# A change to a kernel

A Trainium2 kernel in raw Bass. Each change is traced through the code before it is run; then its result is given, and at the end why.

## The inputs

The reference program's inputs, by name, type and shape:

~~~text
x: float32 [128, 128, 128]
adj: float32 [128, 128]
L0_gnn_Wg0: float32 [128, 128]
L0_gnn_bg0: float32 [128]
L0_gnn_Wg1: float32 [128, 128]
L0_gnn_bg1: float32 [128]
L0_gnn_Wih: float32 [4, 512, 128]
L0_gnn_Whh: float32 [4, 512, 128]
L0_gnn_bih: float32 [4, 512]
L0_gnn_bhh: float32 [4, 512]
L1_gnn_W: float32 [128, 384]
L2_gnn_W1: float32 [256, 128]
L2_gnn_b1: float32 [256]
L2_gnn_g1: float32 [256]
L2_gnn_be1: float32 [256]
L2_gnn_W2: float32 [128, 256]
L2_gnn_b2: float32 [128]
L2_gnn_g2: float32 [128]
L2_gnn_be2: float32 [128]
L3_gnn_W: float32 [3, 128, 128]
L3_gnn_bias: float32 [128]
~~~

## The kernel

This version passes the check below. Parts that the changes do not touch are left out, as marked.

~~~python
from contextlib import ExitStack
import concourse.bass as bass
from concourse import mybir
ALU = mybir.AluOpType
ACT = mybir.ActivationFunctionType
AX = mybir.AxisListType
F32 = mybir.dt.float32
F32R = mybir.dt.float32r
BF16 = mybir.dt.bfloat16
P = 128
EPS = 1e-5
MASKED = -1e30
LANES = 3
LB = 8
LC = LB * P
HALF = LC // 2
GB = 4
GC = GB * P
# ... lines 19 to 22 left out
I, F, G, O = range(4)
# ... lines 24 to 161 left out
def wait_if(eng, sem, value):
    if not (isinstance(value, int) and value <= 0):
        eng.wait_ge(sem, value)
def gnn_stack(nc, x_sbd, adj, adjT, Wg0, bg0, Wg1, bg1, WihT, WhhT, bih, bhh, Wqkv, W1T, b1, g1, be1,
              W2T, b2, g2, be2, W3, bias3, out_tbd):
    B = x_sbd.shape[1]
    UNITS = B // LB
    GROUPS = B // GB
# ... lines 170 to 179 left out
        for at, (what, n, unit) in enumerate(order):
            do(at, what, n, unit, unit % LANES, unit // LANES)
    def groups(eng, order, do, pairs=2):
        for head in range(2 * pairs):
            for what, part, late in order:
                if head >= late:
                    do(what, part, head - late, (head - late) % 2)
        with eng.Fori(pairs, GROUPS // 2) as i:
            for head in range(2):
                for what, part, late in order:
                    do(what, part, i * 2 + (head - late), (head - late) % 2)
        for head in range(GROUPS, GROUPS + max(late for _, _, late in order)):
# ... lines 192 to 197 stand in the diff
            return ctx.enter_context(nc.sbuf_tensor(name, [P, cols], dt))
        def sem(name):
            return ctx.enter_context(nc.semaphore(name))
        def lane_sems(name):
            return [sem(f"{name}_{s}") for s in range(LANES)]
        banks = ctx.enter_context(nc.psum_tensor("banks", [P, 8, 512], F32))
        xs_all = sb("x_all", B * P)
        consts = sb("consts", 1024)
        mask = sb("mask", GC, BF16)
        ident_bf = sb("ident_bf", P, BF16)
        class Area:
            def __init__(self, whole, at=0):
                self.whole, self.at = whole, at
            def take(self, cols):
                self.at += cols
                assert self.at <= self.whole.shape[1], (self.at, self.whole.shape)
                return self.whole[:, self.at - cols:self.at]
        def pair(pool, cols):
            return (pool.take(cols), pool.take(cols))
        def cut(hl, a, b):
            return (hl[0][:, a:b], hl[1][:, a:b])
        c = Area(consts)
# ... lines 220 to 223 left out
        minus_half = c.take(2 * LB)
        bn_cols = c.take(16)
        bn_work = c.take(32)
# ... lines 227 to 233 stand in the diff
        early = ExitStack()
        r = Area(early.enter_context(nc.sbuf_tensor("early_rounded", [P, LANES * 4 * LC + 2 * (7 * 4 + 3) * P + 4 * P],
                                                    F32R)))
        order = list(range(1, LANES)) + [0]
        mid_h = {lane: (pair(r, LC), pair(r, LC)) for lane in order}
# ... lines 239 to 241 left out
        wih_r = pair(r, SKIPS * 4 * P)
# ... lines 243 to 247 left out
        x_in = [f.take(LC) for _ in range(LANES)]
        h_f = [f.take(LC) for _ in range(LANES)]
        gate_all = [f.take(4 * HALF) for _ in range(LANES)]
        gate_f = [[g[:, j * HALF:(j + 1) * HALF] for j in range(4)] for g in gate_all]
        cell_f = [f.take(HALF) for _ in range(LANES)]
        hs_f = [g[O] for g in gate_f]
        w = Area(xs_all)
        raw = {"ih": w.take(SKIPS * 4 * P), "hh": w.take((SKIPS - 1) * 4 * P), "g0": w.take(P), "g1": w.take(P),
               "adjT": w.take(P), "qkv": w.take(3 * P), "adj": w.take(P), "bg0": w.take(P),
# ... lines 257 to 276 stand in the diff
        kd_r = [pair(rm, HEADS * GC) for _ in range(2)]
        fm = Area(mid.enter_context(nc.sbuf_tensor("attention_scratch", [P, 18 * GC], F32)))
        xg = fm.take(GC)
        prob = [fm.take(HEADS * P) for _ in range(GB)]
        probT = [fm.take(HEADS * P) for _ in range(GB)]
        vals = [fm.take(GB * HEADS * VW) for _ in range(2)]
# ... lines 283 to 299 stand in the diff
        ident_zero, ident_one = sem("ident_zero"), sem("ident_one")
        weights_hi, weights_lo = sem("weights_hi"), sem("weights_lo")
# ... lines 302 to 318 left out
        variances, rstds = lane_sems("variances"), lane_sems("rstds")
        x1_kept = lane_sems("x1_kept")
        def mm3(pe, out, wt, mv, start=True, stop=True):
            pe.matmul(out, wt[0], mv[0], start=start, stop=False)
            pe.matmul(out, wt[1], mv[0], start=False, stop=False)
            return pe.matmul(out, wt[0], mv[1], start=False, stop=stop)
        def each_batch(ap):
            return ap.unsqueeze(1).broadcast_to([P, LB // 2, P])
        def f32(ap):
            return ap.bitcast(F32)
        def by_batch(ap, n):
            return ap.rearrange("q (b t) -> q b t", b=n)
# ... lines 331 to 338 left out
        def windows(ap, step):
            p, t, half, nw, _ = step
# ... lines 341 to 358 left out
        def ln_cols(s, nb):
            t = small[s]
            st = t[:, 0:6 * nb].rearrange("q (b k) -> q b k", k=6)
            rest = [t[:, 6 * LB + j * LB:6 * LB + j * LB + nb] for j in range(6)]
            return st, rest
        def ln_statistics(dve, y, s, nb, work, base, done, negate=False):
            st, (d, m2, q, mean, var, _) = ln_cols(s, nb)
            for b in range(nb):
                ins = nc.vector.bn_stats(st[:, b, :], y[:, b * P:(b + 1) * P])
            ins.then_inc(work, 1)
            dve.wait_ge(work, base + 1)
            nc.vector.tensor_tensor(d, st[:, :, 1], st[:, :, 4], ALU.subtract)
            nc.vector.scalar_tensor_tensor(out=m2, in0=st[:, :, 2], scalar=P * EPS, in1=st[:, :, 5],
                                           op0=ALU.add, op1=ALU.add).then_inc(work, 1)
            dve.wait_ge(work, base + 2)
            nc.vector.scalar_tensor_tensor(out=q, in0=d, scalar=0.25, in1=d, op0=ALU.mult, op1=ALU.mult)
            nc.vector.scalar_tensor_tensor(out=mean, in0=d, scalar=-0.5 if negate else 0.5, in1=st[:, :, 4],
                                           op0=ALU.mult, op1=ALU.subtract if negate else ALU.add).then_inc(work, 1)
            dve.wait_ge(work, base + 3)
            nc.vector.scalar_tensor_tensor(out=var, in0=m2, scalar=1.0 / P, in1=q,
                                           op0=ALU.mult, op1=ALU.add).then_inc(done, 1)
        def ln_moments(pool, s, nb, work, base, done):
# ... lines 381 to 383 left out
            nc.gpsimd.tensor_tensor(m2, st[:, :, 2], st[:, :, 5], ALU.add).then_inc(work, 1)
            pool.wait_ge(work, base + 2)
            nc.gpsimd.tensor_tensor(half, d, minus_half[:, 0:nb], ALU.mult)
            nc.gpsimd.tensor_scalar(m2, m2, 1.0 / P, EPS, ALU.mult, ALU.add).then_inc(work, 1)
            pool.wait_ge(work, base + 3)
            nc.gpsimd.tensor_tensor(q, half, half, ALU.mult)
            nc.gpsimd.tensor_tensor(mean, st[:, :, 4], half, ALU.subtract).then_inc(work, 1)
            pool.wait_ge(work, base + 4)
            nc.gpsimd.tensor_tensor(var, m2, q, ALU.add).then_inc(done, 1)
        def ln_sums(y, s, nb):
            st, _ = ln_cols(s, nb)
            for b in range(nb):
                ins = nc.vector.bn_stats(st[:, b, :], y[:, b * P:(b + 1) * P])
            return ins
        def ln_rstd(s, nb):
            _, (_, _, _, _, var, rstd) = ln_cols(s, nb)
            return nc.gpsimd.tensor_tensor(rstd, var, minus_half[:, 0:nb], ALU.pow)
        def ln_apply(dst, y, s, nb):
            _, (_, _, _, mean, _, rstd) = ln_cols(s, nb)
            for b in range(nb):
# ... lines 404 to 409 stand in the diff
        v_sums, v_kept, v_ones, k_zeros, k0_zeros = (sem("v_sums"), sem("v_kept"), sem("v_ones"), sem("k_zeros"),
                                                    sem("k0_zeros"))
        scores, row_max, shifted, exps = sem("scores"), sem("row_max"), sem("shifted"), sem("exps")
        prob_turned, probT_kept, attended = sem("prob_turned"), sem("probT_kept"), sem("attended")
        y_sums = sem("y_sums")
# ... lines 415 to 421 stand in the diff
        late_hi, late_lo = sem("late_hi"), sem("late_lo")
        x2_hi, x2_lo, agg_sums, agg_kept, agg_hi, agg_lo = (sem("x2_hi"), sem("x2_lo"), sem("agg_sums"),
                                                            sem("agg_kept"), sem("agg_hi"), sem("agg_lo"))
        w1_sums, bn1_done = sem("w1_sums"), sem("bn1_done")
# ... lines 426 to 437 stand in the diff
        def key_block(ap, h):
            return ap.rearrange("q (b h j) -> q b h j", b=GB, h=HEADS)[h * DH:(h + 1) * DH, :, h, :]
        def xcols(g, n=GC):
            if isinstance(g, int):
# ... lines 442 to 447 left out
        def _(sp):
            def load(dst, src, sem=weights_in):
                sp.dma_start(dst, src).then_inc(sem, 16)
# ... lines 451 to 456 left out
            def do(at_event, what, n, unit, lane, rr):
                if what == "load":
                    wait_if(sp, norm_work[lane], rr * 5 - 3)
                    sp.dma_start(by_batch(x_in[lane], LB), x_sbd[:, batches_of(unit), :])\
                      .then_inc(x_loaded[lane], 16)
            cycles(ORDER, do)
            for lane in range(1, LANES):
                sp.wait_ge(x1_kept[lane], units_of(lane))
            for dst, src in ((raw2["w1"], W1T), (raw2["w2"], W2T), (raw2["w3"], W3), (nadj, adj), (nadjT, adjT)):
                sp.dma_start(dst, src).then_inc(late_weights_in, 16)
            sp.dma_start(out_bias, bias3.unsqueeze(1)).then_inc(late_weights_in, 16)
            for j, v in enumerate((b1, g1, be1)):
                sp.dma_start(bn_cols[:, 2 * j:2 * j + 2], v).then_inc(late_weights_in, 16)
            for j, v in enumerate((b2, g2, be2)):
                sp.dma_start(bn_cols[:, 6 + j:7 + j], v.unsqueeze(1)).then_inc(late_weights_in, 16)
            def rows(g):
                return slice(g * GB, g * GB + GB) if isinstance(g, int) else bass.ds(g * GB, GB)
            def put_away(g):
                sp.wait_ge(x2_kept, g + 1)
                sp.dma_start(x2_away[:, rows(g), :], by_batch(x2_f, GB)).then_inc(x2_stored, 16)
            put_away(0)
            with sp.Fori(1, GROUPS) as g:
                put_away(g)
            def fetch(g, u):
# ... lines 481 to 487 stand in the diff
                sp.dma_start(out_tbd[:, rows(g), :], by_batch(o_f[u], GB)).then_inc(out_stored[u], 16)
            for g in range(3):
                fetch(g, g % 2)
            with sp.Fori(0, GROUPS // 2 - 2) as i:
                for u in range(2):
                    fetch(i * 2 + (u + 3), (u + 1) % 2)
                    put(i * 2 + u, u)
            fetch(GROUPS - 1, 1)
            for g in range(GROUPS - 4, GROUPS):
                put(g, g % 2)
            for u in range(2):
                sp.wait_ge(out_stored[u], 16 * (GROUPS // 2))
        LATE = 5 + 1 + 6
        @block.gpsimd
        def _(pool):
            nc.gpsimd.memset(ident, 0.0).then_inc(ident_zero, 1)
            nc.gpsimd.memset(minus_half, -0.5).then_inc(pow_ready, 1)
# ... lines 505 to 510 left out
            for n, (name, (hi, lo)) in enumerate(splits[:3]):
                pool.wait_ge(weights_hi, n + 1)
                nc.gpsimd.tensor_tensor(lo, raw[name], f32(hi), ALU.subtract).then_inc(weights_lo, 1)
            pool.wait_ge(pow_ready, 1)
            ORDER = order_of(POOL_ORDER)
            def do(at_event, what, n, unit, lane, rr):
                if what == "split":
                    pool.wait_ge(x_hi[lane], rr + 1)
                    nc.gpsimd.tensor_tensor(x_r[lane][1], x_in[lane], f32(x_r[lane][0]), ALU.subtract)\
                      .then_inc(x_lo[lane], 1)
                if what == "cast":
                    src, dst, view = state_parts(n, lane)
                    pool.wait_ge(states[lane], rr * NSTEP + n + 1)
                    nc.gpsimd.tensor_copy(view(dst[0]), view(src)).then_inc(states_hi[lane], 1)
                if what == "statistics":
                    pool.wait_ge(variances[lane], rr + 1)
                    ln_rstd(lane, LB).then_inc(rstds[lane], 1)
# ... lines 528 to 534 left out
            def do(what, part, g, place):
                if what == "copy":
                    wait_if(pool, x_turned, g)
                    nc.gpsimd.tensor_copy(xg, xcols(g)).then_inc(xg_copied, 1)
                    if isinstance(g, int) and g == 0:
                        prepare()
                    if isinstance(g, int) and g == 1:
                        split_late_weights()
                if what == "rstd":
                    ln_moments(pool, 0, GB, att_work, g * ATT_WORK + 2, var2)
                    pool.wait_ge(var2, g + 1)
                    ln_rstd(0, GB).then_inc(rstd2, 1)
                if what == "add":
                    pool.wait_ge(att_work, g * ATT_WORK + 2)
                    nc.gpsimd.tensor_tensor(y_f, y_f, xcols(g), ALU.add).then_inc(y_sums, 1)
                if what == "x2_low":
                    pool.wait_ge(x2_hi, g + 1)
                    nc.gpsimd.tensor_tensor(x2_r[1], x2_f, f32(x2_r[0]), ALU.subtract).then_inc(x2_lo, 1)
# ... lines 553 to 560 left out
            def split_late_weights():
                for n, (name, (hi, lo)) in enumerate(splits2):
                    pool.wait_ge(late_hi, n + 1)
                    nc.gpsimd.tensor_tensor(lo, raw2[name], f32(hi), ALU.subtract).then_inc(late_lo, 1)
            groups(pool, [("add", 0, 3), ("rstd", 0, 3), ("copy", 0, 0), ("x2_low", 0, 3)], do, pairs=3)
            pool.wait_ge(bn_var, 1)
            nc.gpsimd.tensor_tensor(bn_work[:, 8:10], bn_work[:, 6:8], minus_half[:, 0:2], ALU.pow)\
              .then_inc(bn_rstd, 1)
            pool.wait_ge(bn_var, 2)
# ... lines 570 to 590 stand in the diff
                return nc.scalar.activation(dst, src, ACT.Copy)
            for dst, src in ((raw["ih"], WihT), (raw["hh"], WhhT), (bias_parts[:, 0:SKIPS * 4], bih),
                             (bias_parts[:, SKIPS * 4:2 * SKIPS * 4], bhh), (raw["qkv"], Wqkv), (raw["adj"], adj)):
                act.dma_start(dst, src).then_inc(lstm_weights_in, 16)
            act.wait_ge(weights_in, 16 * NCONV)
            for name, (hi, _) in splits[:3]:
                copy(hi, raw[name]).then_inc(weights_hi, 1)
            act.wait_ge(rows_zero, 1)
            for row in (0, 32, 64):
                copy(bias0_rows[row:row + 1, :], raw["bg0"][row:row + 1, :]).then_inc(rows_hi, 1)
            copy(bias1_rows, raw["bg1"]).then_inc(rows_hi, 1)
            act.wait_ge(rowsum_product, 1)
            copy(rowsum_rows, bank(0, 0)[:, 0:P]).then_inc(rows_hi, 1)
            act.wait_ge(lstm_weights_in, 16 * NLSTM)
            for name, (hi, _) in splits[3:]:
                copy(hi, raw[name]).then_inc(weights_hi, 1)
            act.wait_ge(consts_made, 1)
            ORDER = order_of(ACT_ORDER)
            def do(at_event, what, n, unit, lane, rr):
                if what == "split":
                    act.wait_ge(x_loaded[lane], rr * 16 + 16)
                    copy(x_r[lane][0], x_in[lane]).then_inc(x_hi[lane], 1)
                if what == "gcn":
                    for half in range(2):
                        cols = slice(half * HALF, (half + 1) * HALF)
                        at = 2 * n + half
                        act.wait_ge(gcn_sums[lane], rr * 8 + at + 1)
                        sums = bank(bank_set(what, n, unit), (0, 2, 0, 2)[n] + half)
                        if n == 0 or n == 2:
                            copy(mid_r[lane][0][:, cols], sums).then_inc(gcn_hi[lane], 1)
                        elif n == 1:
                            nc.scalar.activation(h_r[lane][0][:, cols], sums, ACT.Relu).then_inc(gcn_hi[lane], 1)
                        else:
                            nc.scalar.activation(time_major(h_r[lane][0][:, cols]), turned(sums), ACT.Relu)\
                              .then_inc(gcn_hi[lane], 1)
                if what == "gates":
                    step = STEPS[n]
                    cols = step_cols(step)
                    if n:
                        act.wait_ge(states[lane], rr * NSTEP + n)
                    for j, gate in enumerate(step[4]):
                        act.wait_ge(gate_sums[lane], rr * NGATE + gate_at[n] + j + 1)
                        at = (step[0] - 1) * 4 + gate
                        nc.scalar.activation(gate_f[lane][gate][:, 0:cols],
                                             bank(bank_set("lstm", n, unit), gate)[:, 0:cols],
                                             ACT.Tanh if gate == G else ACT.Sigmoid,
                                             bias=lstm_bias[:, at:at + 1]).then_inc(gates_open[lane], 1)
                if what == "tanh":
                    cols = step_cols(STEPS[n])
                    act.wait_ge(cells[lane], rr * NSTEP + n + 1)
                    nc.scalar.activation(gate_f[lane][G][:, 0:cols], cell_f[lane][:, 0:cols], ACT.Tanh)\
                      .then_inc(cell_tanh[lane], 1)
            cycles(ORDER, do)
            def do(what, part, g, place):
# ... lines 645 to 661 left out
                if what == "queries":
                    act.wait_ge(q_sums, g + 1)
                    wait_if(act, scores, g * GB)
                    nc.scalar.activation(q_r[0], banks[:, 5, :], ACT.Copy, scale=DH ** -0.5).then_inc(q_hi, 1)
# ... lines 666 to 668 left out
                if what == "probT":
                    act.wait_ge(prob_turned, g * GB + part + 1)
                    wait_if(act, attended, (g - 1) * GB + part + 1)
                    copy(probT[part], banks[:, 2 + part % 2, :]).then_inc(probT_kept, 1)
                if what == "attended":
                    act.wait_ge(attended, g * GB + GB)
                    for j in range(2):
                        copy(attT[j], banks[:, 6 + j, :]).then_inc(att_kept, 1)
                if what == "round":
                    act.wait_ge(x2_kept, g + 1)
                    wait_if(act, agg_sums, g)
                    copy(x2_r[0], x2_f).then_inc(x2_hi, 1)
                if what == "aggregated":
                    act.wait_ge(agg_sums, g + 1)
                    wait_if(act, w1_sums, g * 2)
                    copy(agg_r[0][0], banks[:, 4, :]).then_inc(agg_hi, 1)
                    copy(xcols(g), banks[:, 4, :]).then_inc(agg_kept, 1)
            groups(act, [("turned", 0, 2), ("exp", 2, 3), ("probT", 0, 3), ("keys", 0, 2), ("probT", 1, 3), ("probT", 2, 3), ("exp", 3, 3), ("queries", 0, 2), ("probT", 3, 3), ("round", 0, 4), ("attended", 0, 3), ("exp", 0, 2), ("exp", 1, 2), ("aggregated", 0, 4)], do, pairs=3)
            act.wait_ge(bn_work_done, 6)
            def hidden(i, u):
                g = i * 2 + u
                for m in range(2):
                    act.wait_ge(w1b_sums, g * 2 + m + 1)
                    wait_if(act, w2_sums, g - 1)
                    nc.scalar.activation(hid_f[u][m], banks[:, 2 * u + m, :], ACT.Relu, bias=bn_work[:, 14 + m:15 + m],
                                         scale=bn_work[:, 10 + m:11 + m]).then_inc(hid_kept, 1)
            def second_sums(i, u):
                g = i * 2 + u
                act.wait_ge(w2_sums, g + 1)
                copy(xcols(g), banks[:, 4 + u, :]).then_inc(z_kept, 1)
# ... lines 699 to 707 left out
            hidden(GROUPS // 2 - 1, 1)
            second_sums(GROUPS // 2 - 1, 0)
            second_sums(GROUPS // 2 - 1, 1)
            act.wait_ge(bn_work_done, 11)
            def do(what, part, g, place):
                if what == "scaled":
                    wait_if(act, z_turned, g)
                    nc.scalar.activation(z_f, xcols(g), ACT.Identity, bias=bn_work[:, 14:15],
                                         scale=bn_work[:, 10:11]).then_inc(z_scaled, 1)
# ... lines 717 to 741 stand in the diff
            dve.wait_ge(ident_one, 1)
            nc.vector.tensor_tensor(lstm_bias, bias_parts[:, 0:4 * SKIPS], bias_parts[:, 4 * SKIPS:8 * SKIPS], ALU.add)
            nc.vector.tensor_copy(ident_bf[:, :], ident)
            for b in range(GB):
                ins = nc.vector.tensor_scalar(mask[:, b * P:(b + 1) * P], raw["adj"], 0.0, MASKED,
                                              ALU.is_equal, ALU.mult)
            ins.then_inc(consts_made, 1)
            for n, (name, (hi, lo)) in enumerate(splits[3:]):
                dve.wait_ge(weights_hi, n + 4)
                nc.vector.tensor_tensor(lo, raw[name], f32(hi), ALU.subtract).then_inc(lstm_weights_lo, 1)
# ... lines 752 to 755 left out
            for row, rows, whole in ((64, bias0_rows, raw["bg0"]), (32, bias1_rows, raw["bg1"]),
                                     (32, rowsum_rows, bank(0, 0)[:, 0:P])):
                nc.vector.tensor_tensor(rows[row:row + 1, :], whole[row:row + 1, :], f32(rows[row:row + 1, :]),
                                        ALU.subtract).then_inc(rows_made, 1)
            ORDER = order_of(DVE_ORDER)
            def do(at_event, what, n, unit, lane, rr):
                if what == "gcn":
                    for half in range(2):
# ... lines 764 to 766 left out
                        sums = bank(bank_set(what, n, unit), (0, 2, 0, 2)[n] + half)
                        if n == 0 or n == 2:
                            nc.vector.tensor_tensor(mid_r[lane][1][:, cols], sums, f32(mid_r[lane][0][:, cols]),
                                                    ALU.subtract).then_inc(gcn_lo[lane], 1)
                        elif n == 1:
                            nc.vector.scalar_tensor_tensor(out=h_r[lane][1][:, cols], in0=sums, scalar=0.0,
                                                           in1=f32(h_r[lane][0][:, cols]), op0=ALU.max,
                                                           op1=ALU.subtract).then_inc(gcn_lo[lane], 1)
                        else:
                            nc.vector.scalar_tensor_tensor(out=time_major(h_r[lane][1][:, cols]),
                                                           in0=turned(sums), scalar=0.0,
                                                           in1=f32(time_major(h_r[lane][0][:, cols])), op0=ALU.max,
                                                           op1=ALU.subtract).then_inc(gcn_lo[lane], 1)
                if what == "cell":
                    step = STEPS[n]
                    p, t, _, _, gates = step
# ... lines 783 to 787 left out
                    if t == 0:
                        nc.vector.tensor_tensor(cell, gi, gg, ALU.mult).then_inc(cells[lane], 1)
# ... lines 790 to 796 left out
                if what == "hidden":
                    step = STEPS[n]
                    p, t, _, _, gates = step
# ... lines 800 to 802 left out
                    src, _, view = state_parts(n, lane)
# ... lines 804 to 844 left out
            def do(what, part, g, place):
# ... lines 846 to 848 left out
                if what == "keys":
                    dve.wait_ge(k_hi, g * HEADS + HEADS)
                    for h in range(HEADS):
                        hi, lo = (key_block(kd_r[place][j], h) for j in range(2))
# ... lines 853 to 915 left out
                nc.vector.tensor_tensor(raw2["hatT"], nadjT, banks[:, 0, 0:P], ALU.mult).then_inc(hat_turned, 1)
# ... lines 917 to 938 left out
            def agg_parts(i, u):
                g = i * 2 + u
                wait_if(dve, w1b_sums, (g - 2) * 2 + 2)
                nc.vector.tensor_copy(agg_r[u][0], xcols(g)).then_inc(aggb_hi, 1)
                dve.wait_ge(aggb_hi, g + 1)
                nc.vector.tensor_tensor(agg_r[u][1], xcols(g), f32(agg_r[u][0]), ALU.subtract).then_inc(aggb_lo, 1)
            def second_stats(i, u):
# ... lines 946 to 949 left out
                nc.vector.bn_stats(dst, xcols(g)).then_inc(bn2_done, 1)
# ... lines 951 to 964 left out
            dve.wait_ge(bn2_done, GROUPS)
# ... lines 966 to 969 left out
            nc.vector.tensor_scalar(bn_work[:, 6:7], bn_work[:, 1:2], EPS, None, ALU.add).then_inc(bn_var, 1)
            dve.wait_ge(bn_work_done, 8)
            nc.vector.tensor_tensor(bn_work[:, 12:13], bn_cols[:, 6:7], bn_work[:, 4:5], ALU.subtract)\
              .then_inc(bn_work_done, 1)
            dve.wait_ge(bn_rstd, 2)
            dve.wait_ge(hid_kept, 2 * GROUPS)
            nc.vector.tensor_tensor(bn_work[:, 10:11], bn_work[:, 8:9], bn_cols[:, 7:8], ALU.mult)\
              .then_inc(bn_work_done, 1)
# ... lines 978 to 1008 stand in the diff
                if event < 2:
                    return
# ... lines 1011 to 1026 left out
            def do(at_event, what, n, unit, lane, rr):
# ... lines 1028 to 1051 left out
                if what == "lstm":
                    step = STEPS[n]
                    p, t, _, _, gates = step
# ... lines 1055 to 1087 left out
            ATTENTION = [("score", 1, 1), ("first", 1, 4), ("score", 2, 1), ("aggregate", 0, 3), ("attended", 0, 2), ("values", 0, 1), ("turn", 0, 0), ("probT", 0, 1), ("score", 3, 1), ("keys", 0, 0), ("first", 0, 3), ("attend", 0, 1), ("probT", 1, 1), ("probT", 2, 1), ("queries", 0, 0), ("attend", 1, 1), ("probT", 3, 1), ("attend", 2, 1), ("attend", 3, 1), ("score", 0, 0)]
# ... lines 1089 to 1091 left out
            def bank_free(what, part, g):
                at = [v[0:2] for v in ATTENTION].index((what, part))
                behind = ATTENTION[at][2]
                for _ in range(8 * len(ATTENTION)):
# ... lines 1096 to 1098 left out
                    user, half, late = ATTENTION[at]
# ... lines 1100 to 1106 left out
            def do(what, part, g, place):
# ... lines 1108 to 1169 left out
                if what == "aggregate":
                    if isinstance(g, int) and g == 0:
                        pe.wait_ge(late_lo, len(splits2))
# ... lines 1173 to 1177 left out
                if what == "first":
                    pe.wait_ge(agg_lo, g + 1)
                    bank_free(what, part, g)
                    mm3(pe, banks[:, 5, :], cut(w1_r, part * P, (part + 1) * P), agg_r[0]).then_inc(w1_sums, 1)
            groups(pe, ATTENTION, do, pairs=3)
            pe.wait_ge(bn1_done, 2 * GROUPS)
            def first_again(i, u):
                g = i * 2 + u
                pe.wait_ge(aggb_lo, g + 1)
                for m in range(2):
                    wait_if(pe, hid_kept, (g - 2) * 2 + m + 1)
                    mm3(pe, banks[:, 2 * u + m, :], cut(w1_r, m * P, (m + 1) * P), agg_r[u]).then_inc(w1b_sums, 1)
# ... lines 1190 to 1211 left out
            pe.wait_ge(bn2_done, GROUPS)
            pe.wait_ge(z_kept, GROUPS)
# ... lines 1214 to 1243 stand in the diff
           L1_gnn_W, L2_gnn_W1, L2_gnn_b1, L2_gnn_g1, L2_gnn_be1, L2_gnn_W2, L2_gnn_b2, L2_gnn_g2, L2_gnn_be2,
           L3_gnn_W, L3_gnn_bias):
# ... lines 1246 to 1276 left out
~~~

## The check

Each version is built for the chip and then run in the instruction-level simulator with its race detector on. The run must end, and the outputs must be finite and agree with the reference within bounds. A version can fail by a data race, a semaphore race, a deadlock, NaN or inf, wrong values, a read of memory that it has not written, or a refusal by the build. The simulator fills memory that was never written with NaN and refuses most reads of bytes that still belong to an earlier tile. The race detector takes semaphore waits and drains, with what follows from them, as order. Queue order serves between TensorE's matmuls and transposes, except in the row-tile case below; on another engine it does not order a compute instruction's write after an earlier compute instruction's read, whatever the distance. It also counts as data races, when nothing orders them, two engines on one PSUM bank and 32-partition quadrant, reads included; two matmuls from different row tiles of one tiling mode into one bank and quadrant; and two Pool instructions in which different Q7 cores both read or both write the same 16 partitions, the cores being counted from each operand's start partition. A wait on an engine's compute instruction covers its earlier compute instructions. Most reads of SBUF or PSUM bytes last written under another tensor's name are refused, padding included.

## Change 1, to the kernel above

~~~diff
--- before.py
+++ after.py
@@ -192,6 +192,19 @@
             for what, part, late in order:
                 if late > head - GROUPS:
                     do(what, part, head - late, (head - late) % 2)
+    def late_groups(eng, order, do):
+        def head_of(head, at):
+            for what, part, late in order:
+                if not isinstance(head, int) or 0 <= head - late < GROUPS:
+                    do(what, part, head - late, (at - late) % 4)
+        warm = 8
+        for head in range(warm):
+            head_of(head, head)
+        with eng.Fori(warm // 4, GROUPS // 4) as i:
+            for at in range(4):
+                head_of(i * 4 + at, at)
+        for head in range(GROUPS, GROUPS + max(late for _, _, late in order)):
+            head_of(head, head)
     ctx = ExitStack()
     with ctx:
         def sb(name, cols, dt=F32):
@@ -227,7 +240,7 @@
         small = [c.take(6 * LB + 6 * LB) for _ in range(LANES)]
         rden = c.take(GB * HEADS)
         maxes = c.take(GB * HEADS)
-        shift_cols = c.take(GB)
+        shift_cols = c.take(2 * GB)
         hat_work = c.take(8)
         ones_sq = c.take(P)
         wqkv_r = pair(Area(sb("wqkv_rounded", 2 * 3 * P, F32R)), 3 * P)
@@ -257,20 +270,20 @@
                "bg1": w.take(P)}
         splits = [("adjT", adjT_r), ("g0", wg0_r), ("g1", wg1_r), ("ih", wih_r), ("hh", whh_r), ("qkv", wqkv_r)]
         early.close()
-        kept_r = Area(sb("kept_rounded", 6 * GC + 2 * 9 * P, F32R))
-        w1_r, w3_r = pair(kept_r, 2 * P), pair(kept_r, 3 * P)
+        kept_r = Area(sb("kept_rounded", 6 * GC + 2 * 6 * P, F32R))
+        w1_r = pair(kept_r, 2 * P)
         hatT_r, adjk_r = pair(kept_r, P), pair(kept_r, 3 * P)
         assert kept_r.whole.shape[1] + 14 * P <= (LANES - 1) * 4 * LC
         kept = Area(sb("kept_scratch", 14 * P + GROUPS * 18))
         raw2 = {"w1": kept.take(2 * P), "w2": kept.take(2 * P), "w3": kept.take(3 * P), "hatT": kept.take(P),
                 "adjk": kept.take(3 * P)}
         nadj, nadjT, diag = kept.take(P), kept.take(P), kept.take(P)
-        splits2 = [("w1", w1_r), ("w3", w3_r), ("hatT", hatT_r), ("adjk", adjk_r)]
+        splits2 = [("w1", w1_r), ("hatT", hatT_r), ("adjk", adjk_r)]
         bn1_stats = kept.take(GROUPS * 2 * 6)
         bn2_stats = kept.take(GROUPS * 6)
         x2_r = pair(kept_r, GC)
         agg_r = [pair(kept_r, GC) for _ in range(2)]
-        x3_r = agg_r
+        x3_r = agg_r[0]
         mid = ExitStack()
         rm = Area(mid.enter_context(nc.sbuf_tensor("attention_rounded", [P, 20 * GC], F32R)))
         xT_r, q_r = pair(rm, GC), pair(rm, GC)
@@ -283,17 +296,16 @@
         attT = [fm.take(GC) for _ in range(2)]
         y_f, x2_f = fm.take(GC), fm.take(GC)
         mid.close()
-        r2 = Area(sb("late_rounded", 6 * GC, F32R))
-        mix_r = pair(r2, GB * 3 * P)
-        f3 = Area(sb("late_scratch", 14 * GC))
-        hid_f = [[f3.take(GC) for _ in range(2)] for _ in range(2)]
-        z_f = f3.take(GC)
-        y3 = f3.take(GC)
-        x3_f = [f3.take(GC) for _ in range(2)]
-        y4 = f3.take(GC)
-        oT_f = f3.take(GC)
+        f3 = Area(sb("late_scratch", 21 * GC))
+        mix_f = [f3.take(GB * 3 * P) for _ in range(2)]
+        z_f, oT_f = f3.take(GC), f3.take(GC)
+        y3 = [f3.take(GC) for _ in range(2)]
+        y4 = [f3.take(GC) for _ in range(2)]
+        x3_f = [f3.take(GC) for _ in range(4)]
         o_f = [f3.take(GC) for _ in range(2)]
         x2_back = [f3.take(GC) for _ in range(2)]
+        hid_f = [[y3[u], y4[u]] for u in range(2)]
+        late_small = f3.take(2 * 12 * 2 * GB)
         x2_away = nc.dram_tensor("x2_away", [P, B, P], F32, kind="Internal").ap()
         weights_in, lstm_weights_in, lstm_weights_lo = sem("weights_in"), sem("lstm_weights_in"), sem("lstm_weights_lo")
         late_weights_in = sem("late_weights_in")
@@ -404,6 +416,10 @@
                 ins = nc.vector.tensor_scalar(dst[:, b * P:(b + 1) * P], y[:, b * P:(b + 1) * P],
                                               mean[:, b:b + 1], rstd[:, b:b + 1], ALU.subtract, ALU.mult)
             return ins
+        def late_cols(u):
+            t = late_small[:, u * 24 * GB:(u + 1) * 24 * GB]
+            st = t[:, 0:12 * GB].rearrange("q (b k) -> q b k", k=6)
+            return [st] + [t[:, (12 + 2 * j) * GB:(14 + 2 * j) * GB] for j in range(5)]
         xg_copied, x_turned, xT_hi, xT_lo = sem("xg_copied"), sem("x_turned"), sem("xT_hi"), sem("xT_lo")
         k_sums, k_hi, k_lo, q_sums, q_hi, q_lo = (sem("k_sums"), sem("k_hi"), sem("k_lo"), sem("q_sums"),
                                                   sem("q_hi"), sem("q_lo"))
@@ -415,7 +431,6 @@
         att_kept, att_turned = sem("att_kept"), sem("att_turned")
         att_work, var2, rstd2, x2_kept = sem("att_work"), sem("var2"), sem("rstd2"), sem("x2_kept")
         ATT_WORK = 6
-        LN_WORK = 4
         hat_work_done, hat_pow, hat_product, hat_turned = (sem("hat_work_done"), sem("hat_pow"),
                                                            sem("hat_product"), sem("hat_turned"))
         adjk_made = sem("adjk_made")
@@ -426,12 +441,11 @@
         bn_work_done, bn_var, bn_rstd = sem("bn_work_done"), sem("bn_var"), sem("bn_rstd")
         aggb_hi, aggb_lo, w1b_sums, hid_kept = sem("aggb_hi"), sem("aggb_lo"), sem("w1b_sums"), sem("hid_kept")
         w2_sums, z_kept, bn2_done = sem("w2_sums"), sem("z_kept"), sem("bn2_done")
-        z_scaled, z_turned, ln3_work, var3, rstd3, x3_kept = (sem("z_scaled"), sem("z_turned"), sem("ln3_work"),
-                                                              sem("var3"), sem("rstd3"), sem("x3_kept"))
-        x3_hi, x3_lo, mixed, mixed_hi, mixed_lo = (sem("x3_hi"), sem("x3_lo"), sem("mixed"), sem("mixed_hi"),
-                                                   sem("mixed_lo"))
+        z_scaled, z_turned, y3_made, y4_made = sem("z_scaled"), sem("z_turned"), sem("y3_made"), sem("y4_made")
+        late_work, late_var, late_rstd, shift4 = sem("late_work"), sem("late_var"), sem("late_rstd"), sem("shift4")
+        x3_kept, mixed, mixes_kept = sem("x3_kept"), sem("mixed"), sem("mixes_kept")
         w3_sums, w3_kept, o_turned = sem("w3_sums"), sem("w3_kept"), sem("o_turned")
-        ln4_work, var4, rstd4, shift4 = sem("ln4_work"), sem("var4"), sem("rstd4"), sem("shift4")
+        x3_hi, x3_lo = sem("x3_hi"), sem("x3_lo")
         x2_stored, x2_loaded = sem("x2_stored"), [sem(f"x2_loaded_{u}") for u in range(2)]
         out_ready, out_stored = sem("out_ready"), [sem(f"out_stored_{u}") for u in range(2)]
         NCONV, NLSTM = 5, 6
@@ -481,7 +495,7 @@
                 if isinstance(g, int) and g == 0:
                     sp.wait_ge(x2_stored, 16 * GROUPS)
                     sp.wait_ge(bn1_done, 2 * GROUPS)
-                wait_if(sp, ln3_work, (g - 2) * LN_WORK + 1)
+                wait_if(sp, y3_made, g - 1)
                 sp.dma_start(by_batch(x2_back[u], GB), x2_away[:, rows(g), :]).then_inc(x2_loaded[u], 16)
             def put(g, u):
                 sp.wait_ge(out_ready, g + 1)
@@ -570,21 +584,27 @@
             nc.gpsimd.tensor_tensor(bn_work[:, 8:9], bn_work[:, 6:7], minus_half[:, 0:1], ALU.pow)\
               .then_inc(bn_rstd, 1)
             def do(what, part, g, place):
-                if what == "third":
-                    pool.wait_ge(var3, g + 1)
-                    ln_rstd(0, GB).then_inc(rstd3, 1)
-                if what == "third_low":
-                    pool.wait_ge(x3_hi, g + 1)
-                    nc.gpsimd.tensor_tensor(x3_r[place][1], x3_f[place], f32(x3_r[place][0]), ALU.subtract)\
-                      .then_inc(x3_lo, 1)
-                if what == "fourth":
-                    pool.wait_ge(var4, g + 1)
-                    wait_if(pool, out_ready, g)
-                    ln_rstd(1, GB).then_inc(rstd4, 1)
-                    pool.wait_ge(rstd4, g + 1)
-                    _, (_, _, _, mean, _, rstd) = ln_cols(1, GB)
-                    nc.gpsimd.tensor_tensor(shift_cols, mean, rstd, ALU.mult).then_inc(shift4, 1)
-            groups(pool, [("third", 0, 0), ("fourth", 0, 2), ("third_low", 0, 0)], do, pairs=3)
+                pool.wait_ge(late_var, g + 1)
+                wait_if(pool, out_ready, g - 5)
+                wait_if(pool, x3_kept, g - 1)
+                _, _, _, mean, var, rstd = late_cols(place % 2)
+                lo = GB if isinstance(g, int) and g >= GROUPS else 0
+                hi = GB if isinstance(g, int) and g < 4 else 2 * GB
+                nc.gpsimd.tensor_tensor(rstd[:, lo:hi], var[:, lo:hi], minus_half[:, lo:hi], ALU.pow)\
+                  .then_inc(late_rstd, 1)
+                pool.wait_ge(late_rstd, g + 1)
+                if hi == GB:
+                    nc.gpsimd.memset(shift_cols[:, (place % 2) * GB:(place % 2) * GB + GB], 0.0).then_inc(shift4, 1)
+                else:
+                    nc.gpsimd.tensor_tensor(shift_cols[:, (place % 2) * GB:(place % 2) * GB + GB],
+                                            mean[:, GB:2 * GB], rstd[:, GB:2 * GB], ALU.mult).then_inc(shift4, 1)
+            for head in range(8):
+                do("rstds", 0, head, head % 4)
+            with pool.Fori(2, GROUPS // 4) as i:
+                for at in range(4):
+                    do("rstds", 0, i * 4 + at, at)
+            for head in range(GROUPS, GROUPS + 4):
+                do("rstds", 0, head, head % 4)
         @block.scalar
         def _(act):
             def copy(dst, src):
@@ -717,25 +737,28 @@
                 if what == "x3":
                     act.wait_ge(x3_kept, g + 1)
                     wait_if(act, mixed, (g - 1) * GB)
-                    copy(x3_r[place][0], x3_f[place]).then_inc(x3_hi, 1)
+                    copy(x3_r[0], x3_f[place]).then_inc(x3_hi, 1)
                 if what == "mixed":
                     act.wait_ge(mixed, g * GB + part + 1)
-                    wait_if(act, w3_sums, g)
+                    wait_if(act, w3_sums, g - 1)
                     at = part * 3 * P
-                    copy(mix_r[0][:, at:at + 3 * P], banks[:, 2 + part, 0:3 * P]).then_inc(mixed_hi, 1)
+                    copy(mix_f[place % 2][:, at:at + 3 * P], banks[:, 2 + part, 0:3 * P]).then_inc(mixes_kept, 1)
                 if what == "sums":
                     act.wait_ge(w3_sums, g + 1)
                     wait_if(act, o_turned, g)
                     nc.scalar.activation(oT_f, banks[:, 1, :], ACT.Identity, bias=out_bias).then_inc(w3_kept, 1)
                 if what == "norm":
-                    act.wait_ge(shift4, g + 1)
-                    wait_if(act, out_stored[place], (g - place) * 8)
-                    _, (_, _, _, _, _, rstd) = ln_cols(1, GB)
+                    act.wait_ge(shift4, g + 5)
+                    wait_if(act, out_stored[place % 2], (g - place % 2) * 8)
+                    _, _, _, _, _, rstd = late_cols(place % 2)
                     for b in range(GB):
-                        ins = nc.scalar.activation(o_f[place][:, b * P:(b + 1) * P], y4[:, b * P:(b + 1) * P],
-                                                   ACT.Identity, bias=shift_cols[:, b:b + 1], scale=rstd[:, b:b + 1])
+                        at = (place % 2) * GB + b
+                        ins = nc.scalar.activation(o_f[place % 2][:, b * P:(b + 1) * P],
+                                                   y4[place % 2][:, b * P:(b + 1) * P], ACT.Identity,
+                                                   bias=shift_cols[:, at:at + 1], scale=rstd[:, GB + b:GB + b + 1])
                     ins.then_inc(out_ready, 1)
-            groups(act, [("x3", 0, 2), ("sums", 0, 3), ("scaled", 0, 0), ("mixed", 0, 2), ("mixed", 1, 2), ("mixed", 2, 2), ("mixed", 3, 2), ("norm", 0, 3)], do, pairs=3)
+            late_groups(act, [("norm", 0, 5), ("x3", 0, 2), ("sums", 0, 4), ("scaled", 0, 0), ("mixed", 0, 3), ("mixed", 1, 3), ("mixed", 2, 3),
+                              ("mixed", 3, 3)], do)
         @block.vector
         def _(dve):
             dve.wait_ge(lstm_weights_in, 16 * NLSTM)
@@ -978,31 +1001,79 @@
             dve.wait_ge(bn_work_done, 10)
             nc.vector.scalar_tensor_tensor(out=bn_work[:, 14:15], in0=bn_work[:, 12:13], scalar=bn_work[:, 10:11],
                                            in1=bn_cols[:, 8:9], op0=ALU.mult, op1=ALU.add).then_inc(bn_work_done, 1)
-            def do(what, part, g, place):
-                if what == "third":
-                    dve.wait_ge(z_turned, g + 1)
-                    wait_if(dve, x3_kept, g)
-                    dve.wait_ge(x2_loaded[place], (g - place) * 8 + 16)
-                    nc.vector.tensor_tensor(y3, banks[:, 0, :], x2_back[place], ALU.add).then_inc(ln3_work, 1)
-                    dve.wait_ge(ln3_work, g * LN_WORK + 1)
-                    ln_statistics(dve, y3, 0, GB, ln3_work, g * LN_WORK + 1, var3)
-                if what == "third_norm":
-                    dve.wait_ge(rstd3, g + 1)
-                    wait_if(dve, x3_lo, g - 1)
-                    wait_if(dve, ln4_work, (g - 2) * LN_WORK + 1)
-                    ln_apply(x3_f[place], y3, 0, GB).then_inc(x3_kept, 1)
-                if what == "mixed":
-                    at = part * 3 * P
-                    dve.wait_ge(mixed_hi, g * GB + part + 1)
-                    nc.vector.tensor_tensor(mix_r[1][:, at:at + 3 * P], banks[:, 2 + part, 0:3 * P],
-                                            f32(mix_r[0][:, at:at + 3 * P]), ALU.subtract).then_inc(mixed_lo, 1)
-                if what == "fourth":
-                    dve.wait_ge(o_turned, g + 1)
-                    wait_if(dve, out_ready, g)
-                    nc.vector.tensor_tensor(y4, banks[:, 6, :], x3_f[place], ALU.add).then_inc(ln4_work, 1)
-                    dve.wait_ge(ln4_work, g * LN_WORK + 1)
-                    ln_statistics(dve, y4, 1, GB, ln4_work, g * LN_WORK + 1, var4, negate=True)
-            groups(dve, [("third_norm", 0, 2), ("third", 0, 1), ("fourth", 0, 3), ("mixed", 0, 2), ("mixed", 1, 2), ("mixed", 2, 2), ("mixed", 3, 2)], do, pairs=3)
+            def statistics(k, third, fourth, place):
+                st, d, m2, mean, var, _ = late_cols(place % 2)
+                lo, hi = (0 if third else GB), (2 * GB if fourth else GB)
+                d, m2, mean, var = (col[:, lo:hi] for col in (d, m2, mean, var))
+                st = st[:, lo:hi, :]
+                dve.wait_ge(late_work, k * 3 + 1)
+                nc.vector.tensor_tensor(d, st[:, :, 1], st[:, :, 4], ALU.subtract)
+                nc.vector.scalar_tensor_tensor(out=m2, in0=st[:, :, 2], scalar=P * EPS, in1=st[:, :, 5],
+                                               op0=ALU.add, op1=ALU.add).then_inc(late_work, 1)
+                dve.wait_ge(late_work, k * 3 + 2)
+                nc.vector.scalar_tensor_tensor(out=var, in0=d, scalar=0.25, in1=d, op0=ALU.mult, op1=ALU.mult)
+                if third:
+                    nc.vector.scalar_tensor_tensor(out=mean[:, 0:GB], in0=d[:, 0:GB], scalar=0.5, in1=st[:, 0:GB, 4],
+                                                   op0=ALU.mult, op1=ALU.add)
+                if fourth:
+                    nc.vector.scalar_tensor_tensor(out=mean[:, -GB:], in0=d[:, -GB:], scalar=-0.5,
+                                                   in1=st[:, -GB:, 4], op0=ALU.mult, op1=ALU.subtract)
+                nc.vector.tensor_scalar(m2, m2, 1.0 / P, None, ALU.mult).then_inc(late_work, 1)
+                dve.wait_ge(late_work, k * 3 + 3)
+                nc.vector.tensor_tensor(var, m2, var, ALU.add).then_inc(late_var, 1)
+            def add_third(g, place):
+                st = late_cols(place % 2)[0]
+                dve.wait_ge(z_turned, g + 1)
+                wait_if(dve, late_rstd, g - 1)
+                wait_if(dve, x3_kept, g - 1)
+                dve.wait_ge(x2_loaded[place % 2], (g - place % 2) * 8 + 16)
+                nc.vector.tensor_tensor(y3[place % 2], banks[:, 0, :], x2_back[place % 2], ALU.add)\
+                  .then_inc(y3_made, 1)
+                dve.wait_ge(y3_made, g + 1)
+                for b in range(GB):
+                    ins = nc.vector.bn_stats(st[:, b, :], y3[place % 2][:, b * P:(b + 1) * P])
+                return ins
+            def add_fourth(g, place):
+                st = late_cols(place % 2)[0]
+                dve.wait_ge(o_turned, g + 1)
+                wait_if(dve, out_ready, g - 1)
+                nc.vector.tensor_tensor(y4[place % 2], banks[:, 6, :], x3_f[place], ALU.add).then_inc(y4_made, 1)
+                dve.wait_ge(y4_made, g + 1)
+                for b in range(GB):
+                    ins = nc.vector.bn_stats(st[:, GB + b, :], y4[place % 2][:, b * P:(b + 1) * P])
+                return ins
+            def norm_third(g, place):
+                _, _, _, mean, _, rstd = late_cols(place % 2)
+                dve.wait_ge(late_rstd, g + 1)
+                wait_if(dve, y4_made, g - 3)
+                for b in range(GB):
+                    ins = nc.vector.tensor_scalar(x3_f[place][:, b * P:(b + 1) * P],
+                                                  y3[place % 2][:, b * P:(b + 1) * P], mean[:, b:b + 1],
+                                                  rstd[:, b:b + 1], ALU.subtract, ALU.mult)
+                ins.then_inc(x3_kept, 1)
+            def low_third(g, place):
+                dve.wait_ge(x3_hi, g + 1)
+                nc.vector.tensor_tensor(x3_r[1], x3_f[place], f32(x3_r[0]), ALU.subtract).then_inc(x3_lo, 1)
+            def late_round(k, at):
+                third = not isinstance(k, int) or k < GROUPS
+                fourth = not isinstance(k, int) or k >= 4
+                if fourth:
+                    ins = add_fourth(k - 4, at)
+                if third:
+                    ins = add_third(k, at)
+                ins.then_inc(late_work, 1)
+                if not isinstance(k, int) or 1 <= k <= GROUPS:
+                    norm_third(k - 1, (at - 1) % 4)
+                statistics(k, third, fourth, at)
+                if not isinstance(k, int) or 1 <= k <= GROUPS:
+                    low_third(k - 1, (at - 1) % 4)
+            for k in range(8):
+                late_round(k, k % 4)
+            with dve.Fori(2, GROUPS // 4) as i:
+                for at in range(4):
+                    late_round(i * 4 + at, at)
+            for k in range(GROUPS, GROUPS + 4):
+                late_round(k, k % 4)
         @block.tensor
         def _(pe):
             def banks_free(event):
@@ -1214,30 +1285,31 @@
             def do(what, part, g, place):
                 if what == "turn":
                     pe.wait_ge(z_scaled, g + 1)
-                    wait_if(pe, ln3_work, (g - 1) * LN_WORK + 1)
+                    wait_if(pe, y3_made, g)
                     for b in range(GB):
                         ins = pe.transpose(banks[:, 0, b * P:(b + 1) * P], z_f[:, b * P:(b + 1) * P], ident)
                     ins.then_inc(z_turned, 1)
                 if what == "mix":
                     pe.wait_ge(x3_lo, g + 1)
-                    wait_if(pe, mixed_lo, (g - 1) * GB + part + 1)
-                    mm3(pe, banks[:, 2 + part, 0:3 * P], cut(x3_r[place], part * P, (part + 1) * P), adjk_r)\
+                    wait_if(pe, mixes_kept, (g - 1) * GB + part + 1)
+                    mm3(pe, banks[:, 2 + part, 0:3 * P], cut(x3_r, part * P, (part + 1) * P), adjk_r)\
                         .then_inc(mixed, 1)
                 if what == "sums":
-                    pe.wait_ge(mixed_lo, g * GB + GB)
+                    pe.wait_ge(mixes_kept, g * GB + GB)
                     wait_if(pe, w3_kept, g)
+                    mixes = mix_f[place % 2].rearrange("q (b k t) -> q b k t", b=GB, k=3)
                     for k in range(3):
-                        mixes = [m.rearrange("q (b k t) -> q b k t", b=GB, k=3)[:, :, k, :] for m in mix_r]
-                        ins = mm3(pe, by_batch(banks[:, 1, :], GB), cut(w3_r, k * P, (k + 1) * P), mixes,
-                                  start=k == 0, stop=k == 2)
+                        ins = pe.matmul(by_batch(banks[:, 1, :], GB), raw2["w3"][:, k * P:(k + 1) * P],
+                                        mixes[:, :, k, :], start=k == 0, stop=k == 2)
                     ins.then_inc(w3_sums, 1)
                 if what == "back":
                     pe.wait_ge(w3_kept, g + 1)
-                    wait_if(pe, ln4_work, (g - 1) * LN_WORK + 1)
+                    wait_if(pe, y4_made, g)
                     for b in range(GB):
                         ins = pe.transpose(banks[:, 6, b * P:(b + 1) * P], oT_f[:, b * P:(b + 1) * P], ident)
                     ins.then_inc(o_turned, 1)
-            groups(pe, [("mix", 2, 3), ("mix", 3, 3), ("sums", 0, 3), ("back", 0, 3), ("mix", 0, 2), ("turn", 0, 0), ("mix", 1, 2)], do, pairs=3)
+            late_groups(pe, [("sums", 0, 4), ("mix", 0, 3), ("mix", 1, 3), ("mix", 2, 3), ("mix", 3, 3), ("back", 0, 4),
+                             ("turn", 0, 0)], do)
 _INS = ['x', 'adj', 'adjT', 'Wg0', 'bg0', 'Wg1', 'bg1', 'WihT', 'WhhT', 'bih', 'bhh', 'Wqkv', 'W1T', 'b1', 'g1', 'be1',
         'W2T', 'b2', 'g2', 'be2', 'W3', 'bias3']
 def kernel(x, adj, L0_gnn_Wg0, L0_gnn_bg0, L0_gnn_Wg1, L0_gnn_bg1, L0_gnn_Wih, L0_gnn_Whh, L0_gnn_bih, L0_gnn_bhh,
~~~

### Trace

1. Hunks in order.
   - `late_groups` is a new scheduler: 8 warm heads, a `Fori` of four heads a trip, then a tail.
   - `shift_cols` grows to 8 columns.
   - `kept_rounded` loses `w3_r`, `splits2` loses w3, and `x3_r` becomes `agg_r[0]`, one pair.
   - `late_rounded` goes. `late_scratch` becomes 21*GC with `mix_f`, paired y3/y4, four `x3_f` and `late_small`; `hid_f` now aliases y3/y4.
   - `late_cols` is added.
   - Semaphores are renamed: y3_made, y4_made, late_work, late_var, late_rstd, mixes_kept.
   - SP `fetch` waits on y3_made.
   - Pool gets a merged `rstds` pass.
   - ACT x3, mixed, norm and their order change.
   - DVE gets `late_round`, with both norms' statistics merged.
   - PE waits change, and w3 becomes a plain fp32 product.

2. Space. `late_scratch` takes 6+2+2+2+4+2+2 = 20 GC plus 192 columns, within 21 GC. `late_rounded` plus the old scratch was 20 GC, so this grows by 2048 bytes, while `kept_rounded` shrinks by 6*P*4 = 3072 bytes. The attention areas, 38 GC, stay larger than the late ones. `kept_r` takes 4P+2P+6P = 12P plus 6 GC, exactly its size. `late_cols` ends at column 88 of 96 and yields six items, matching every unpacking. This closes.

3. Does `hid_f` on y3/y4 clash? `add_third(0)` waits z_turned 1. PE reaches that transpose only after z_kept GROUPS and after its own second-layer matmuls, and DVE waited hid_kept 2*GROUPS. The hidden values are dead by then. `late_small` lies over the old `xg`, whose readers are older PE instructions behind the same chain. Its columns are written before use: rounds 0 to 3 touch only 0:GB on both DVE and Pool.

4. w3: PE now reads `raw2["w3"]` in fp32 with `mix_f` in fp32, legal for TensorE. The SP load writes those bytes. PE's wait on `late_lo` follows ACT's late copies, but the waits on `late_weights_in` are in left-out lines, so the exact value is not visible.

5. Statistics buffers by parity. Round k overwrites `st` read in round k-2. DVE itself waited `late_work` (k-2)*3+3, which covers both instructions that read it. m2 and var of round k-2 finish with late_var k-1. `add_third(k)` waits late_rstd k-1, which follows it. In a tail round `add_fourth(k-4)` waits out_ready k-5, that is norm(k-6), which waited shift4 k-1. The columns are ordered on both paths.

6. y3, y4, rstd and shift columns. y3[g%2] is rewritten after x3_kept g-1, so norm_third(g-2) has finished. y4 is rewritten after out_ready g-1. Pool rewrites rstd at round k after x3_kept k-1 and out_ready k-5, the last readers of each half. norm(g) waits shift4 g+5, which is round g+4, where that group's fourth statistics are made. Parities agree.

7. Is one `x3_r` pair safe? ACT:
   `wait_if(act, mixed, (g - 1) * GB)`
   `copy(x3_r[0], x3_f[place])`.
   PE increments mixed four times a group: after group g-1 it stands at 4g. The wait for 4(g-1) proves only group g-2. With two pairs that was enough; now group g-1 reads the very same bytes. For g=0 there is no earlier mix. For g=1 the value is 0, so no wait is emitted. For g=10 it asks 36, while mix(9) ends at 40.

8. Does another chain order mix(0) before x3(1)? ACT at head 3 issues x3(1), then scaled(3), then mixed(0): its wait for mix(0) comes afterwards. x3(1) needs x3_kept 2, from norm_third(1) in DVE round 2. That round needs z_turned 3, from turn(2), the last item of PE head 2. mix(0) is in PE head 3, after it. mix(0) needs only x3_lo 1, made in round 1 by low_third(0). So ACT's write of `x3_r[0]` and PE's reads of it are unordered both ways.

9. The low part: `low_third` waits only `x3_hi` g+1 and then writes `x3_r[1]`, with no wait on mixed. For g=1 it inherits the ordering of x3(1), which lacks mix(0). The same holds in a middle trip: x3(10) waits mixed 36, and turn(11) precedes mix(9) in PE head 12. Both halves of the pair are exposed, and the skill's big-picture page says that engines run in parallel and that access without synchronisation is a hazard.

10. Other single or double buffers. `mix_f[g%2]`: ACT waits w3_sums g-1, so the sums of g-2 are read. PE overwrites banks 2 to 5 only after mixes_kept of group g-1. `x3_f[g%4]` is rewritten after y4_made g-3, the add of g-4; ACT's x3(g-4) read and the low part are behind that through mixed and sums. Bank 0 has y3_made g, bank 6 has y4_made g. These close.

11. Tail counts. x3_kept is incremented for 1 <= k <= GROUPS, so it ends at GROUPS. Pool rounds run to GROUPS+3 and carry `wait_if(pool, x3_kept, g - 1)`. Round GROUPS+1 asks GROUPS and passes. Round GROUPS+2 asks GROUPS+1, which nothing supplies. Pool then stops, shift4 lacks its last two counts, norm(GROUPS-2) never runs, and SP waits for out_ready. This is a real hang, but at the very end of the late phase.

12. Weighing. Two faults stand: the overwrite of `x3_r` beside mix(g-1), unordered on every schedule and first met with group 1 at head 3; and the Pool wait beyond the total of x3_kept, met at round GROUPS+2. The first comes many groups earlier and the race detector judges it by order, whatever the timing. The forecast is a data race on `x3_r`, with the hang as the alternative.

Verdict before the run: it fails with a data race (chance of passing: 2 in 100).

### Result

The version failed with a data race.

~~~text
RaceCondition: Single-core race (core 0)
WRITE(kept_rounded) without proper synchronization with prior op READ(kept_rounded) which is PE instruction #7809, but this WRITE is only synchronized with PE instructions through #7806.
Prior Instruction I-13756 :  PE Matmult out=[dt.float32@banks_set+1024:[[4096, 128], [1, 384]]] in=[dt.float32r@kept_rounded_set+1152:[[4608, 128], [1, 384]], dt.float32r@kept_rounded_set+2560:[[4608, 128], [1, 128]]] start_tensor_calc=False stop_tensor_calc=True tile_size=(128, 128) tile_position=(0, 0)  update:S[mixed]++1
Current Instruction I-3513 : ACT Activation wait:S[x3_kept]>=2 out=[dt.float32r@kept_rounded_set+2560:[[4608, 128], [1, 512]]] in=[dt.float32@late_scratch_set+6656:[[10752, 128], [1, 512]], 0, 1, 0] func=ActivationFunctionType.Copy  update:S[x3_hi]++1
~~~

## Trying a fix

Steps 7 and 8: I-3513 is x3(1), `x3_kept`>=2, writing `kept_rounded` 2560; I-13756, PE #7809, reads it for `mixed`, ordered only through #7806. Repair: wait `g * GB`. Also mended: step 11's Pool count, and `put(0)` blocking `fetch(4)`, which round 4 needs before `shift4` reaches 5.

~~~diff
--- before.py
+++ after.py
@@ -501,11 +501,10 @@
                 sp.wait_ge(out_ready, g + 1)
                 sp.dma_start(out_tbd[:, rows(g), :], by_batch(o_f[u], GB)).then_inc(out_stored[u], 16)
-            for g in range(3):
+            for g in range(4):
                 fetch(g, g % 2)
             with sp.Fori(0, GROUPS // 2 - 2) as i:
                 for u in range(2):
-                    fetch(i * 2 + (u + 3), (u + 1) % 2)
+                    fetch(i * 2 + (u + 4), u)
                     put(i * 2 + u, u)
-            fetch(GROUPS - 1, 1)
             for g in range(GROUPS - 4, GROUPS):
                 put(g, g % 2)
@@ -587,5 +586,5 @@
                 pool.wait_ge(late_var, g + 1)
                 wait_if(pool, out_ready, g - 5)
-                wait_if(pool, x3_kept, g - 1)
+                wait_if(pool, x3_kept, min(g - 1, GROUPS) if isinstance(g, int) else g - 1)
                 _, _, _, mean, var, rstd = late_cols(place % 2)
                 lo = GB if isinstance(g, int) and g >= GROUPS else 0
@@ -737,5 +736,5 @@
                 if what == "x3":
                     act.wait_ge(x3_kept, g + 1)
-                    wait_if(act, mixed, (g - 1) * GB)
+                    wait_if(act, mixed, g * GB)
                     copy(x3_r[0], x3_f[place]).then_inc(x3_hi, 1)
                 if what == "mixed":
~~~

The high write now follows every mix of group g-1, and `low_third` inherits that through `x3_hi`. PE head h issues mix(h-3) before `back` and `turn`, so ACT's wait in head h closes no cycle. Pool's tail wait stops at GROUPS. Four first fetches plus the loop reach GROUPS-1 exactly, each ahead of the put that depends on it. The remaining risk is a count or an order in lines left out. Chance of passing: 82 in 100.

The patched version passed the check.

The run confirms the three edits together; none was tested alone, and no chip ran the patched version. The wait on `g * GB` cures the race with the order that one pair needs. It gives up the high copy of one group beside the mixes of the group before. The change's single pair, new schedules and merged statistics stay. The printed lines show no further place to mend.

## Why change 1 failed

For the race, a write on one engine must be ordered after every earlier read of the same bytes on another engine, by semaphore waits or drains and what follows from them; the check's terms give this rule. Before the change, two alternating pairs protected these lines: a wait that proved group g-2 read was enough.

A chip could be harmed, since the skill's big-picture page calls unsynchronised concurrent access a real hazard; group 1 could replace weights that mix(0) still needs. That effect was not run.

A second fault lay in SP's order. A queue must not put a wait ahead of the load on which that wait depends. The change puts `add_fourth(k - 4, at)` and `add_third(k, at)` in one round before its statistics, so `put(g)` depends on `fetch(g + 4)`. SP's loop still issued `fetch(i * 2 + (u + 3), (u + 1) % 2)` before `put(i * 2 + u, u)`, only three groups ahead. The third rule is that a tail wait must not exceed its semaphore's final total.

The trace in hindsight. The forecast of the race was right. Steps 7 and 8 decided it, down to the group pair.

Step 5 is false in "both instructions that read it": `st` is read by the difference, the m2 sum and one or two means, so three or four instructions. The wait on `(k-2)*3+3` covers all of them, so its conclusion holds.

Step 4 rested on left-out lines for the late weights; the pass settles that doubt for the simulator.

Step 11's count is right, but it and step 12 miss an earlier hang. By the printed order SP would stop in `put(0)` with `fetch(4)` still behind it, so Pool would not have reached round GROUPS+2. The failing run stopped at the race, so neither hang was seen; the patched version removes both. Comparing the prefetch distance with the new lag of four rounds would have found the earlier one.

To carry over. When a change reduces a rotating pair to one buffer, recompute each writer's reuse wait: a count proving group g-2 was read must become one proving group g-1, unless another chain already orders those reads first. When it lengthens the lag between a load and the output that depends on it, recount how far ahead the loading queue runs. When one loop runs past the group count, compare each wait in its tail with that semaphore's final total.
